# Ordering of the GpSimd memsets that zero the border of the padded convolution buffer

A Trainium2 kernel in raw Bass, reviewed for correctness before it was run.

## The reference

~~~python
import numpy as np
import jax
import jax.numpy as jnp
def _softmax(x, axis=-1):
    return jax.nn.softmax(x, axis=axis)
def _gelu(x):
    return jax.nn.gelu(x, approximate=True)
def _silu(x):
    return jax.nn.silu(x)
def _sigmoid(x):
    return jax.nn.sigmoid(x)
def _layernorm(x, axis=-1, eps=1e-5):
    m = jnp.mean(x, axis=axis, keepdims=True)
    v = jnp.var(x, axis=axis, keepdims=True)
    return (x - m) / jnp.sqrt(v + eps)
def _scatter_add(tgt, idx, src, axis=0):
    return tgt.at[idx].add(src)
def _segment_sum(src, seg, n):
    return jax.ops.segment_sum(src, seg, n)
kernel_name = 'mk_conv_preact_d2_conv_nchw256_67e2cb'
def setup_inputs(seed: int = 0):
    np.random.seed(seed)
    _w = jnp.asarray
    def _rec_inputs():
        import jax
        import jax.numpy as jnp
        _gk = jax.random.key(seed)
        x = -7.109e-05 + 0.9999 * jax.random.normal(jax.random.fold_in(_gk, 1), (16, 256, 128, 128), jnp.float32)
        return x
    x = _rec_inputs()
    def _L0_conv_setup():
        import jax, jax.numpy as jnp
        import numpy as np
        DIM_ACTIVE = 64
        C_LL = 16
        EPS = 1e-05
        def _haar_forward(x):
            xe = x[:, :, 0::2, :]
            xo = x[:, :, 1::2, :]
            l = xe + xo
            h = xe - xo
            ll = (l[..., 0::2] + l[..., 1::2]) * 0.5
            lh = (l[..., 0::2] - l[..., 1::2]) * 0.5
            hl = (h[..., 0::2] + h[..., 1::2]) * 0.5
            hh = (h[..., 0::2] - h[..., 1::2]) * 0.5
            return (ll, lh, hl, hh)
        def _ilv_w(a, b):
            return jnp.stack([a, b], axis=-1).reshape(a.shape[:-1] + (a.shape[-1] * 2,))
        def _ilv_h(a, b):
            B, C, Hh, W = a.shape
            return jnp.stack([a, b], axis=3).reshape(B, C, Hh * 2, W)
        def _haar_inverse(ll, lh, hl, hh, H, W):
            l = _ilv_w(ll + lh, ll - lh)
            h = _ilv_w(hl + hh, hl - hh)
            out = _ilv_h(l + h, l - h)
            return out[:, :, :H, :W] * 0.5
        def _dwconv(x, w, pad):
            return jax.lax.conv_general_dilated(x, w, window_strides=(1, 1), padding=pad, dimension_numbers=('NCHW', 'OIHW', 'NCHW'), feature_group_count=x.shape[1])
        key = jax.random.key(seed)
        ks = jax.random.split(key, 8)
        B, C, H, W = (16, 256, 128, 128)
        x = jax.random.normal(ks[0], (B, C, H, W), jnp.float32)
        w_ll = jax.random.normal(ks[1], (C_LL, 1, 3, 3), jnp.float32) * 0.1
        w_lh = jax.random.normal(ks[2], (C_LL, 1, 1, 3), jnp.float32) * 0.1
        w_hl = jax.random.normal(ks[3], (C_LL, 1, 3, 1), jnp.float32) * 0.1
        w_hh = jax.random.normal(ks[4], (C_LL, 1, 3, 3), jnp.float32) * 0.1
        bn_gamma = jnp.ones((C,), jnp.float32)
        bn_beta = jnp.zeros((C,), jnp.float32)
        bn_mean = jax.random.normal(ks[5], (C,), jnp.float32) * 0.1
        bn_var = jax.random.uniform(ks[6], (C,), jnp.float32) * 0.5 + 0.5
        return {'x': x, 'w_ll': w_ll, 'w_lh': w_lh, 'w_hl': w_hl, 'w_hh': w_hh, 'bn_gamma': bn_gamma, 'bn_beta': bn_beta, 'bn_mean': bn_mean, 'bn_var': bn_var}
    _L0_conv_all = _L0_conv_setup()
    _L0_conv_in = {k: v for k, v in _L0_conv_all.items() if k in ('w_ll', 'w_lh', 'w_hl', 'w_hh', 'bn_gamma', 'bn_beta', 'bn_mean', 'bn_var', )}
    del _L0_conv_all
    def _L1_conv_setup():
        import jax, jax.numpy as jnp
        import numpy as np
        IN_DIM, OUT_DIM, BW = (256, 256, 2)
        EPS = 0.001
        def _build_mask_eye(out_dim, in_dim, bw):
            m = np.zeros((out_dim, in_dim), np.float32)
            eye = np.zeros((out_dim, in_dim), np.float32)
            L = min(in_dim, out_dim)
            out_pos = np.linspace(0, out_dim - 1, L)
            in_pos = np.linspace(0, in_dim - 1, L)
            for k in range(L):
                o = int(round(float(out_pos[k])))
                i = int(round(float(in_pos[k])))
                m[max(0, o - bw):min(out_dim - 1, o + bw) + 1, max(0, i - bw):min(in_dim - 1, i + bw) + 1] = 1.0
                eye[o, i] = 1.0
            return (m, eye)
        key = jax.random.key(seed)
        kx, kp = jax.random.split(key)
        x = jax.random.normal(kx, (8, IN_DIM, 256, 256), dtype=jnp.float32)
        P = jax.random.normal(kp, (OUT_DIM, IN_DIM), dtype=jnp.float32)
        m, eye = _build_mask_eye(OUT_DIM, IN_DIM, BW)
        return {'x': x, 'P': P, 'mask': jnp.asarray(m), 'eye': jnp.asarray(eye)}
    _L1_conv_all = _L1_conv_setup()
    _L1_conv_in = {k: v for k, v in _L1_conv_all.items() if k in ('P', 'mask', 'eye', )}
    del _L1_conv_all
    return {
        "x": x,
        "L0_conv_w_ll": _L0_conv_in["w_ll"],
        "L0_conv_w_lh": _L0_conv_in["w_lh"],
        "L0_conv_w_hl": _L0_conv_in["w_hl"],
        "L0_conv_w_hh": _L0_conv_in["w_hh"],
        "L0_conv_bn_gamma": _L0_conv_in["bn_gamma"],
        "L0_conv_bn_beta": _L0_conv_in["bn_beta"],
        "L0_conv_bn_mean": _L0_conv_in["bn_mean"],
        "L0_conv_bn_var": _L0_conv_in["bn_var"],
        "L1_conv_P": _L1_conv_in["P"],
        "L1_conv_mask": _L1_conv_in["mask"],
        "L1_conv_eye": _L1_conv_in["eye"],
    }
def reference(x, L0_conv_w_ll, L0_conv_w_lh, L0_conv_w_hl, L0_conv_w_hh, L0_conv_bn_gamma, L0_conv_bn_beta, L0_conv_bn_mean, L0_conv_bn_var, L1_conv_P, L1_conv_mask, L1_conv_eye):
    import jax
    import jax.numpy as jnp
    def _L0_conv_ref(x, w_ll, w_lh, w_hl, w_hh, bn_gamma, bn_beta, bn_mean, bn_var):
        import jax, jax.numpy as jnp
        import numpy as np
        DIM_ACTIVE = 64
        C_LL = 16
        EPS = 1e-05
        def _haar_forward(x):
            xe = x[:, :, 0::2, :]
            xo = x[:, :, 1::2, :]
            l = xe + xo
            h = xe - xo
            ll = (l[..., 0::2] + l[..., 1::2]) * 0.5
            lh = (l[..., 0::2] - l[..., 1::2]) * 0.5
            hl = (h[..., 0::2] + h[..., 1::2]) * 0.5
            hh = (h[..., 0::2] - h[..., 1::2]) * 0.5
            return (ll, lh, hl, hh)
        def _ilv_w(a, b):
            return jnp.stack([a, b], axis=-1).reshape(a.shape[:-1] + (a.shape[-1] * 2,))
        def _ilv_h(a, b):
            B, C, Hh, W = a.shape
            return jnp.stack([a, b], axis=3).reshape(B, C, Hh * 2, W)
        def _haar_inverse(ll, lh, hl, hh, H, W):
            l = _ilv_w(ll + lh, ll - lh)
            h = _ilv_w(hl + hh, hl - hh)
            out = _ilv_h(l + h, l - h)
            return out[:, :, :H, :W] * 0.5
        def _dwconv(x, w, pad):
            return jax.lax.conv_general_dilated(x, w, window_strides=(1, 1), padding=pad, dimension_numbers=('NCHW', 'OIHW', 'NCHW'), feature_group_count=x.shape[1])
        B, C, H, W = x.shape
        xa = x[:, :DIM_ACTIVE]
        xp = x[:, DIM_ACTIVE:]
        a_ll = xa[:, :C_LL]
        a_lh = xa[:, C_LL:2 * C_LL]
        a_hl = xa[:, 2 * C_LL:3 * C_LL]
        a_hh = xa[:, 3 * C_LL:]
        z = jnp.zeros_like
        ll = _dwconv(_haar_forward(a_ll)[0], w_ll, ((1, 1), (1, 1)))
        p_ll = _haar_inverse(ll, z(ll), z(ll), z(ll), H, W)
        lh = _dwconv(_haar_forward(a_lh)[1], w_lh, ((0, 0), (1, 1)))
        p_lh = _haar_inverse(z(lh), lh, z(lh), z(lh), H, W)
        hl = _dwconv(_haar_forward(a_hl)[2], w_hl, ((1, 1), (0, 0)))
        p_hl = _haar_inverse(z(hl), z(hl), hl, z(hl), H, W)
        hh = _dwconv(_haar_forward(a_hh)[3], w_hh, ((1, 1), (1, 1)))
        p_hh = _haar_inverse(z(hh), z(hh), z(hh), hh, H, W)
        y = jnp.concatenate([p_ll, p_lh, p_hl, p_hh, xp], axis=1)
        inv = jax.lax.rsqrt(bn_var + EPS)
        scale = (bn_gamma * inv)[None, :, None, None]
        shift = (bn_beta - bn_gamma * bn_mean * inv)[None, :, None, None]
        return jax.nn.silu(y * scale + shift)
    def _L1_conv_ref(x, P, mask, eye):
        import jax, jax.numpy as jnp
        import numpy as np
        IN_DIM, OUT_DIM, BW = (256, 256, 2)
        EPS = 0.001
        def _build_mask_eye(out_dim, in_dim, bw):
            m = np.zeros((out_dim, in_dim), np.float32)
            eye = np.zeros((out_dim, in_dim), np.float32)
            L = min(in_dim, out_dim)
            out_pos = np.linspace(0, out_dim - 1, L)
            in_pos = np.linspace(0, in_dim - 1, L)
            for k in range(L):
                o = int(round(float(out_pos[k])))
                i = int(round(float(in_pos[k])))
                m[max(0, o - bw):min(out_dim - 1, o + bw) + 1, max(0, i - bw):min(in_dim - 1, i + bw) + 1] = 1.0
                eye[o, i] = 1.0
            return (m, eye)
        W = jax.nn.softplus(P) * mask + EPS * eye
        return jnp.einsum('oi,bihw->bohw', W, x)
    def _gn(v, G=32, eps=1e-5):
        B_, C_, H_, W_ = v.shape
        g = v.reshape(B_, G, C_ // G, H_, W_)
        m = jnp.mean(g, axis=(2, 3, 4), keepdims=True)
        s = jnp.var(g, axis=(2, 3, 4), keepdims=True)
        return ((g - m) / jnp.sqrt(s + eps)).reshape(v.shape)
    def _ln_c(v, eps=1e-6):
        m = jnp.mean(v, axis=1, keepdims=True)
        s = jnp.var(v, axis=1, keepdims=True)
        return (v - m) / jnp.sqrt(s + eps)
    def _ln_t(v, eps=1e-5):
        m = jnp.mean(v, axis=-1, keepdims=True)
        s = jnp.var(v, axis=-1, keepdims=True)
        return (v - m) / jnp.sqrt(s + eps)
    def _to_tokens(v):
        B_, C_, H_, W_ = v.shape
        return v.reshape(B_, C_, H_ * W_).transpose(0, 2, 1)
    def _from_tokens(t, like):
        B_, C_, H_, W_ = like.shape
        return t.transpose(0, 2, 1).reshape(B_, C_, H_, W_)
    x = x + _L0_conv_ref(_gn(x), L0_conv_w_ll, L0_conv_w_lh, L0_conv_w_hl, L0_conv_w_hh, L0_conv_bn_gamma, L0_conv_bn_beta, L0_conv_bn_mean, L0_conv_bn_var)
    x = x + _L1_conv_ref(_gn(x), L1_conv_P, L1_conv_mask, L1_conv_eye)
    return x
_drawn_inputs = setup_inputs
def setup_inputs(seed=0):
    import zlib
    import numpy as np
    out = dict(_drawn_inputs(seed))
    spreads = {'L0_conv_bn_gamma': (1.0, 0.2), 'L0_conv_bn_beta': (0.0, 0.1)}
    factors = {'L0_conv_w_ll': 2.983, 'L0_conv_w_lh': 4.815, 'L0_conv_w_hl': 4.546, 'L1_conv_eye': 200.0}
    for name, (base, spread) in spreads.items():
        noise = np.random.default_rng([zlib.crc32(name.encode()), seed]).standard_normal(out[name].shape)
        drawn = base * np.exp(spread * noise) if base else spread * noise
        out[name] = jnp.asarray(drawn.astype(out[name].dtype))
    for name, factor in factors.items():
        out[name] = (out[name] * factor).astype(out[name].dtype)
    return out
~~~

## The kernel before

This version failed with a data race:

~~~text
RaceCondition: Serialization hazard (Pool instruction with Q7 core 4 writing SBUF partitions 64-79 then Pool instruction with Q7 core 0 writing SBUF partitions 64-79): the earlier instruction is Pool instruction #6 and engine Pool is only synchronized with Pool instructions through #4 when the current instruction issues; two Q7 cores both reading, or both writing, the same 16 SBUF partitions at the same time can corrupt data and hang the Pool engine (seen on trn2 hardware). Make the Pool engine wait for the earlier instruction's completion before it issues the current one.
Earlier instruction:
I-12636 :  PL Memset out=[dt.float32@cpad_set+65:[[2640, 128], [66, 40]]] mode=Const constant=0 
Current instruction:
I-12638 :  PL Memset out=[dt.float32@cpad_set+171535:[[2640, 64], [1, 64]]] mode=Const constant=0  update:S[pads_zero]++1
~~~

~~~python
from contextlib import ExitStack
import concourse.bass as bass
import numpy as np
from concourse import mybir
F32 = mybir.dt.float32
BF16 = mybir.dt.bfloat16
I32 = mybir.dt.int32
ALU = mybir.AluOpType
ACT = mybir.ActivationFunctionType
AX = mybir.AxisListType
P = 128
BATCH, CHANNELS, HEIGHT, WIDTH = 16, 256, 128, 128
PIXELS = HEIGHT * WIDTH
ACTIVE = 64
KIND = ACTIVE // 4
ROWS = 8
CHUNK = ROWS * WIDTH
NQ = HEIGHT // ROWS
HALF = CHUNK // 2
GROUP = 8
QROWS, QW = ROWS // 2, WIDTH // 2
BLOCKS = NQ // 2
PAIRS = BLOCKS // 2
BROWS = 2 * QROWS
GN_EPS, BN_EPS, W_EPS = 1e-5, 1e-5, 1e-3
UNROLL = 4
ROW_OF = [10, 12, 14] + [1, 3, 5, 7, 9] + [11, 13, 15] + [0, 2, 4, 6, 8]
K_OF = [ROW_OF.index(q) for q in range(NQ)]
T1_ORDER = [k for i in range(5) for k in (3 + i, 11 + i)] + [k for i in range(3) for k in (i, 8 + i)]
SLOTS = 42
def slot(tile, k, image):
    n = image % UNROLL
    if tile == 0:
        if k < 3:
            return k
        if k < 8:
            return 3 + 4 * (k - 3) + n
        if k < 11:
            return 23 + 2 * (k - 8) + n % 2
        return 29 + 2 * (k - 11) + n % 2
    if k < 3:
        return 23 + 2 * k + (n + 1) % 2
    if k < 8:
        return 3 + 4 * (k - 3) + (n - 1) % 4
    if k < 11:
        return 39 + (k - 8)
    return 3 + 4 * (k - 11) + (n - 2) % 4
STATS_A, STATS_B = 4, 12
BN0_AT = [[0, 1, 2, 3], [4, 5, 6, 7], [8, 9, 10], [11, 12, 13], [14, 15]]
HAAR_AT = {0: [0, 1], 1: [2, 3], 2: [4, 5], 3: [6, 7, 8, 9], 4: [10, 11], 5: [12, 13], 6: [14, 15]}
BN1_AT = {5: [0], 6: [1, 2], 7: [3, 4], 8: [5, 6], 9: [7, 8], 10: [9, 10], 11: [11, 12], 12: [13, 14, 15]}
BLOCK_AT = {5 + b: b for b in range(BLOCKS)}
T1_AT = {13: range(0, 5), 14: range(5, 10), 15: range(10, 16)}
ACT_BOTH = 5
SQ_DVE0 = [3, 7, 11, 15]
SQ_DVE1 = [1, 3, 5, 7, 9, 11, 13, 15]
SQ_ACT0 = [q for q in range(NQ) if q not in SQ_DVE0]
SQ_ACT1 = [c for c in range(NQ) if c not in SQ_DVE1]
SQ_ACT = len(SQ_ACT0) + len(SQ_ACT1)
def build(nc, x, P_t, mask_t, eye_t, w_ll, w_lh, w_hl, w_hh, gamma, beta, mean, var, consts, out):
    x_d = x.rearrange("b c h w -> b c (h w)")
    out_d = out.rearrange("b c h w -> b c (h w)")
    nc.disable_value_cache = True
    with ExitStack() as ctx:
        def sb(name, shape, dt=F32):
            return ctx.enter_context(nc.sbuf_tensor(name, shape, dt))
        def sem(name):
            return ctx.enter_context(nc.semaphore(name))
        xs = sb("xs", [P, SLOTS, CHUNK])
        stage = sb("stage", [P, 2, 2, CHUNK])
        wt = sb("wt", [P, 2, CHANNELS])
        lhs = sb("lhs", [P, 2, 2, CHANNELS])
        bias = sb("bias", [P, 2, 2])
        cn = sb("cn", [P, 3 * P + 5])
        lv = sb("lv", [ACTIVE, QROWS, WIDTH])
        cpad = sb("cpad", [P, PAIRS, BROWS + 2, QW + 2])
        prod = sb("prod", [P, 2, BROWS, QW])
        u = sb("u", [P, PAIRS, BROWS, QW])
        junk_a = sb("junk_a", [P, CHUNK], BF16)
        junk_v = sb("junk_v", [P, CHUNK], BF16)
        bnst = sb("bnst", [P, 2, 2 * NQ, 6])
        sums = sb("sums", [P, 2, NQ])
        squares = sb("squares", [P, 2, NQ])
        st = sb("st", [P, 4])
        gs = sb("gs", [P, 4])
        sm = sb("sm", [P, 6, 4])
        rs = sb("rs", [P, 2, 2])
        rs2 = sb("rs2", [P, 2])
        rm2 = sb("rm2", [P, 2])
        pas = sb("pas", [P, 2, 2])
        acts = sb("acts", [P, 5])
        edge = sb("edge", [P, 9])
        edge_m = sb("edge_m", [P, 9])
        pt = sb("pt", [P, 2, 4])
        taps = sb("taps", [P, 9])
        bnp = sb("bnp", [P, 4, 3])
        bns = sb("bns", [P, 4])
        bsh = sb("bsh", [P, 3])
        ident, grp, grp_b = cn[:, 0:P], cn[:, P:2 * P], cn[:, 2 * P:3 * P]
        sign4, ll4 = cn[:, 3 * P:3 * P + 4], cn[:, 3 * P + 4:3 * P + 5]
        sign_h, sign_v = cn[:, 3 * P + 1:3 * P + 2], cn[:, 3 * P + 2:3 * P + 3]
        mm = [ctx.enter_context(nc.psum_tensor(f"mm{m}", [P, CHUNK], F32)) for m in range(2)]
        silu = ctx.enter_context(nc.psum_tensor("silu", [P, 2 * CHUNK], F32))
        x_in = [[sem(f"x{t}_in_{q}") for q in range(NQ)] for t in range(2)]
        params_in = sem("params_in")
        mm_done = sem("mm_done")
        emptied = [sem(f"emptied_{m}") for m in range(2)]
        stored = [[sem(f"stored_{m}_{i}") for i in range(2)] for m in range(2)]
        haar_done = sem("haar_done")
        prod_done = sem("prod_done")
        conv_done = sem("conv_done")
        edges_done = sem("edges_done")
        silu0_done = sem("silu0_done")
        silu1_done = sem("silu1_done")
        added = sem("added")
        squared = sem("squared")
        stats_in = sem("stats_in")
        stats_out = sem("stats_out")
        scales_ready = sem("scales_ready")
        lhs_ready = sem("lhs_ready")
        bias_mm = sem("bias_mm")
        bias_ready = sem("bias_ready")
        dve_step = sem("dve_step")
        setup_v = sem("setup_v")
        setup_a = sem("setup_a")
        pads_zero = sem("pads_zero")
        def chunk_of(t, k, image):
            return xs[:, slot(t, k, image), :]
        P_sb = stage[:, 0, 0, 0:512].rearrange("p (t o) -> p t o", t=2)
        mask_sb = stage[:, 0, 0, 512:1024].rearrange("p (t o) -> p t o", t=2)
        eye_sb = stage[:, 0, 1, 0:512].rearrange("p (t o) -> p t o", t=2)
        exp_sb = stage[:, 0, 1, 512:1024].rearrange("p (t o) -> p t o", t=2)
        abs_sb = stage[:, 1, 0, 0:512].rearrange("p (t o) -> p t o", t=2)
        block = ctx.enter_context(nc.Block())
        @block.sync
        def _(sp):
            def load(t, k, image, wrap):
                q = ROW_OF[k]
                sp.dma_start(chunk_of(t, k, wrap), x_d[image, t * P:(t + 1) * P, q * CHUNK:(q + 1) * CHUNK]) \
                    .then_inc(x_in[t][q], 16)
            def param(dst, src):
                sp.dma_start(dst, src, allow_slow_non_contiguous=True).then_inc(params_in, 16)
            def period(n, wrap, more, after):
                for s in range(NQ):
                    if s < 3 or s < 11 and more or s >= 11 and after:
                        if more:
                            sp.wait_ge(mm_done, n * 32 + (2 * s + 2))
                    if more and s < 3:
                        for q in (10 + 2 * s, 11 + 2 * s):
                            load(0, K_OF[q], n + 1, wrap + 1)
                    elif more and s < 11:
                        for i in (2 * (s - 3), 2 * (s - 3) + 1):
                            load(1, T1_ORDER[i], n + 1, wrap + 1)
                    elif after and s >= 11:
                        for q in (2 * (s - 11), 2 * (s - 11) + 1):
                            load(0, K_OF[q], n + 2, wrap + 2)
                    q = ROW_OF[s]
                    for m in range(2):
                        sp.wait_ge(emptied[m], n * NQ + (s + 1))
                        sp.dma_start(out_d[n, m * P:(m + 1) * P, q * CHUNK:(q + 1) * CHUNK],
                                     stage[:, m, s % 2, :]).then_inc(stored[m][s % 2], 16)
            for q in range(4):
                load(0, K_OF[q], 0, 0)
            for j, v in enumerate((gamma, beta, mean, var)):
                column = v.rearrange("(c o) -> c o", o=1)
                param(bnp[:, j, 0:1], column[0:P, :])
                param(bnp[:, j, 1:2], column[P:2 * P, :])
                param(bnp[0:ACTIVE, j, 2:3], column[0:ACTIVE, :])
                param(bnp[ACTIVE:P, j, 2:3], column[0:ACTIVE, :])
            param(cn[:, :], consts)
            sp.wait_ge(setup_v, 1)
            for lane in (0, ACTIVE):
                param(taps[lane:lane + KIND, :], w_ll.rearrange("c o h w -> c (o h w)"))
                param(taps[lane + KIND:lane + 2 * KIND, 3:6], w_lh.rearrange("c o h w -> c (o h w)"))
                param(taps[lane + 2 * KIND:lane + 3 * KIND, 1:8:3], w_hl.rearrange("c o h w -> c (o h w)"))
                param(taps[lane + 3 * KIND:lane + 4 * KIND, :], w_hh.rearrange("c o h w -> c (o h w)"))
            for dst, src in ((P_sb, P_t), (mask_sb, mask_t), (eye_sb, eye_t)):
                param(dst, src.rearrange("(t p) o -> p t o", p=P))
            for q in range(4, NQ):
                load(0, K_OF[q], 0, 0)
            for k in T1_ORDER:
                load(1, k, 0, 0)
            for q in range(10):
                load(0, K_OF[q], 1, 1)
            with sp.Fori(0, BATCH // UNROLL - 1) as turn:
                for c in range(UNROLL):
                    period(sp.snap(turn * UNROLL + c), c, True, True)
            for n in range(BATCH - UNROLL, BATCH):
                period(n, n % UNROLL, n + 1 < BATCH, n + 2 < BATCH)
            for m in range(2):
                for i in range(2):
                    sp.wait_ge(stored[m][i], 16 * BATCH * NQ // 2)
        PARAMS = 16 * (16 + 1 + 8 + 3)
        @block.tensor
        def _(pe):
            def group_stats(N, event, columns):
                pe.wait_ge(stats_in, N * 3 + (event + 1))
                if event == 0:
                    pe.matmul(silu[:, 2:4], grp_b, st[:, 0:2], start=True, stop=True)
                pe.matmul(silu[:, 0:columns], grp, st[:, 0:columns], start=True, stop=True) \
                    .then_inc(stats_out, 1)
            def layer2_ready(N, wrap):
                group_stats(N, 2, 4)
                pe.wait_ge(lhs_ready, N + 1)
                for m in range(2):
                    for t in range(2):
                        last = pe.matmul(silu[:, m:m + 1], wt[:, t, m * P:(m + 1) * P], rm2[:, t:t + 1],
                                         start=t == 0, stop=t == 1)
                last.then_inc(bias_mm, 1)
            def period(n, wrap, products, prepares):
                N = n + 1
                for s in range(NQ):
                    for m in range(2) if products else ():
                        if not (isinstance(n, int) and n * NQ + s == 0):
                            pe.wait_ge(emptied[m], n * NQ + s)
                        for h in range(2):
                            for t in range(2):
                                last = pe.matmul(mm[m][:, h * HALF:(h + 1) * HALF],
                                                 lhs[:, wrap % 2, t, m * P:(m + 1) * P],
                                                 xs[:, slot(t, s, wrap), h * HALF:(h + 1) * HALF],
                                                 start=t == 0, stop=t == 1)
                        last.then_inc(mm_done, 1)
                    if prepares and s == STATS_A:
                        group_stats(N, 0, 2)
                    if prepares and s == STATS_B:
                        group_stats(N, 1, 2)
                if prepares:
                    layer2_ready(N, wrap + 1)
            period(-1, -1, False, True)
            with pe.Fori(0, BATCH // UNROLL - 1) as turn:
                for c in range(UNROLL):
                    period(pe.snap(turn * UNROLL + c), c, True, True)
            for n in range(BATCH - UNROLL, BATCH):
                period(n, n % UNROLL, True, n + 1 < BATCH)
        @block.scalar
        def _(act):
            act.wait_ge(setup_v, 2)
            act.activation(exp_sb, abs_sb, ACT.Exp, scale=-1.0).then_inc(setup_a, 1)
            act.wait_ge(setup_a, 1)
            act.activation(abs_sb, exp_sb, ACT.Ln, bias=1.0).then_inc(setup_a, 1)
            def empty(n, wrap, s, m):
                act.wait_ge(mm_done, n * 32 + (2 * s + m + 1))
                if not (isinstance(n, int) and n == 0 and s < 2):
                    act.wait_ge(stored[m][s % 2], n * 128 + 16 * (s // 2))
                act.activation(stage[:, m, s % 2, :], mm[m][:, :], ACT.Identity,
                               bias=bias[:, wrap % 2, m:m + 1]).then_inc(emptied[m], 1)
            def square(N, wrap, t, i, turn):
                q = i if t == 0 else ROW_OF[T1_ORDER[i]]
                act.wait_ge(added, N * 32 + (16 * t + i + 1))
                if not (isinstance(N, int) and N == 0 and turn == 0):
                    act.wait_ge(squared, N * SQ_ACT + turn)
                act.activation(junk_a[:, :], chunk_of(t, K_OF[q], wrap), ACT.Square,
                               accum_out=squares[:, t, i:i + 1]).then_inc(squared, 1)
            def silu_block(N, wrap, b):
                if b == 0:
                    act.wait_ge(scales_ready, N * 2 + 1)
                else:
                    act.wait_ge(added, N * 32 + 2 * b)
                for j in range(2):
                    act.activation(silu[ACTIVE:P, j * CHUNK:(j + 1) * CHUNK],
                                   xs[ACTIVE:P, slot(0, K_OF[2 * b + j], wrap), :], ACT.Silu,
                                   scale=pas[ACTIVE:P, 0, 0:1], bias=pas[ACTIVE:P, 0, 1:2])
                lane = ACTIVE * (b % 2)
                pixels = silu[0:ACTIVE, :].rearrange("p (i a j b) -> p a b i j", a=2, j=QW, b=2)
                act.wait_ge(edges_done, N * PAIRS + (b // 2 + 1))
                for a in range(2):
                    for c in range(2):
                        j = 2 * a + c
                        last = act.activation(pixels[:, a, c, :, :], u[lane:lane + ACTIVE, b // 2, :, :], ACT.Silu,
                                              scale=acts[lane:lane + ACTIVE, j:j + 1],
                                              bias=acts[lane:lane + ACTIVE, 4:5])
                last.then_inc(silu0_done, 1)
            def silu_chunk(N, wrap, i):
                if i == 0:
                    act.wait_ge(scales_ready, N * 2 + 2)
                elif i >= 2:
                    act.wait_ge(added, N * 32 + (16 + i - 1))
                act.activation(silu[:, (i % 2) * CHUNK:(i % 2 + 1) * CHUNK], chunk_of(1, T1_ORDER[i], wrap), ACT.Silu,
                               scale=pas[:, 1, 0:1], bias=pas[:, 1, 1:2]).then_inc(silu1_done, 1)
            def period(n, wrap, products, prepares):
                N, wrap_n = n + 1, wrap + 1
                turn = 0
                if products:
                    act.wait_ge(bias_ready, n + 1)
                for s in range(NQ):
                    if prepares and s in BLOCK_AT:
                        silu_block(N, wrap_n, BLOCK_AT[s])
                    if prepares and s in T1_AT:
                        for i in T1_AT[s]:
                            silu_chunk(N, wrap_n, i)
                            if i == T1_AT[s][2] and products:
                                empty(n, wrap, s, 0)
                            if i - 2 in SQ_ACT1:
                                square(N, wrap_n, 1, i - 2, turn)
                                turn += 1
                    elif products:
                        empty(n, wrap, s, 0)
                    if products and (s < ACT_BOTH or not prepares):
                        empty(n, wrap, s, 1)
                    if prepares and s - 1 in BLOCK_AT:
                        for q in (2 * BLOCK_AT[s - 1], 2 * BLOCK_AT[s - 1] + 1):
                            if q in SQ_ACT0:
                                square(N, wrap_n, 0, q, turn)
                                turn += 1
                if prepares:
                    for i in (NQ - 2, NQ - 1):
                        if i in SQ_ACT1:
                            square(N, wrap_n, 1, i, turn)
                            turn += 1
                    assert turn == SQ_ACT
            period(-1, -1, False, True)
            with act.Fori(0, BATCH // UNROLL - 1) as turn:
                for c in range(UNROLL):
                    period(act.snap(turn * UNROLL + c), c, True, True)
            for n in range(BATCH - UNROLL, BATCH):
                period(n, n % UNROLL, True, n + 1 < BATCH)
        @block.gpsimd
        def _(pool):
            pool.memset(cpad[:, :, :, 0:1], 0.0)
            pool.memset(cpad[:, :, :, QW + 1:QW + 2], 0.0)
            pool.memset(cpad[0:ACTIVE, 0, 0, 1:QW + 1], 0.0)
            pool.memset(cpad[ACTIVE:P, PAIRS - 1, BROWS + 1, 1:QW + 1], 0.0).then_inc(pads_zero, 1)
            def convolve(N, pb, first):
                if pb == 0 and not first:
                    pool.wait_ge(silu0_done, N * BLOCKS)
                pool.wait_ge(haar_done, N * NQ + min(4 * pb + 5, NQ))
                pool.wait_ge(params_in, PARAMS)
                acc = u[:, pb, :, :]
                for tap in range(9):
                    dy, dx = tap // 3, tap % 3
                    c = cpad[:, pb, dy:dy + BROWS, dx:dx + QW]
                    dst = acc if tap == 0 else prod[:, tap % 2, :, :]
                    pool.tensor_scalar(dst, c, taps[:, tap:tap + 1], 0.0, ALU.mult, ALU.add).then_inc(prod_done, 1)
                    if tap:
                        pool.wait_ge(prod_done, N * 9 * PAIRS + (9 * pb + tap + 1))
                        last = pool.tensor_tensor(acc, acc, prod[:, tap % 2, :, :], ALU.add)
                last.then_inc(conv_done, 1)
            for pb in range(PAIRS):
                convolve(0, pb, True)
            with pool.Fori(1, BATCH) as N:
                for pb in range(PAIRS):
                    convolve(N, pb, False)
        @block.vector
        def _(dve):
            def small(chain, last):
                last.then_inc(chain[0], 1)
                chain[2] += 1
                dve.wait_ge(chain[0], chain[1] + chain[2])
            def rsqrt(chain, dst, nv, w, eps):
                a, b, i0, y, hv = (sm[:, j, 0:w] for j in range(1, 6))
                small(chain, dve.tensor_scalar(a, nv, -1.0, eps, ALU.mult, ALU.max))
                dve.tensor_scalar(hv, a, -0.5, None, ALU.mult)
                small(chain, dve.tensor_scalar(i0.bitcast(I32), a.bitcast(I32), 1, None, ALU.logical_shift_right))
                small(chain, dve.tensor_scalar(y.bitcast(I32), i0.bitcast(I32), -1.0, float(0x5F3759DF), ALU.mult, ALU.add))
                for step in range(3):
                    small(chain, dve.tensor_tensor(b, y, y, ALU.mult))
                    small(chain, dve.tensor_tensor(a, b, hv, ALU.mult))
                    small(chain, dve.scalar_tensor_tensor(out=dst if step == 2 else y, in0=a, scalar=1.5, in1=y,
                                                          op0=ALU.add, op1=ALU.mult))
            chain = [setup_v, 0, 0]
            small(chain, dve.memset(taps[:, :], 0.0))
            dve.wait_ge(params_in, PARAMS)
            small(chain, dve.scalar_tensor_tensor(out=abs_sb, in0=P_sb, scalar=-1.0, in1=P_sb, op0=ALU.mult, op1=ALU.max))
            dve.wait_ge(setup_a, 2)
            small(chain, dve.scalar_tensor_tensor(out=exp_sb, in0=P_sb, scalar=0.0, in1=abs_sb, op0=ALU.max, op1=ALU.add))
            small(chain, dve.tensor_tensor(P_sb, exp_sb, mask_sb, ALU.mult))
            small(chain, dve.scalar_tensor_tensor(out=wt[:, :, :], in0=eye_sb, scalar=W_EPS, in1=P_sb, op0=ALU.mult, op1=ALU.add))
            small(chain, dve.tensor_scalar(sm[:, 0, 0:3], bnp[:, 3, :], -1.0, -BN_EPS, ALU.mult, ALU.add))
            rsqrt(chain, sm[:, 0, 0:3], sm[:, 0, 0:3], 3, 0.0)
            small(chain, dve.tensor_tensor(bns[:, 0:3], sm[:, 0, 0:3], bnp[:, 0, :], ALU.mult))
            small(chain, dve.tensor_scalar(bns[:, 3:4], bns[:, 2:3], 0.25, None, ALU.mult))
            small(chain, dve.tensor_tensor(sm[:, 1, 0:3], bns[:, 0:3], bnp[:, 2, :], ALU.mult))
            small(chain, dve.tensor_tensor(bsh[:, :], bnp[:, 1, :], sm[:, 1, 0:3], ALU.subtract))
            by_row = taps[:, :].rearrange("p (y x) -> p y x", y=3)
            by_col = taps[:, :].rearrange("p (y x) -> p x y", y=3)
            small(chain, dve.tensor_reduce(sm[:, 2, 0:3], by_col, AX.X, ALU.add))
            small(chain, dve.tensor_reduce(sm[:, 3, 0:3], by_row, AX.X, ALU.add))
            small(chain, dve.tensor_reduce(sm[:, 4, 0:1], taps[:, :], AX.X, ALU.add))
            small(chain, dve.tensor_scalar(edge[:, 0:2], sm[:, 2, 0:3:2], ll4, None, ALU.mult))
            small(chain, dve.tensor_scalar(edge[:, 2:4], sm[:, 3, 0:3:2], ll4, None, ALU.mult))
            small(chain, dve.tensor_scalar(edge[:, 4:6], taps[:, 0:3:2], ll4, -1.0, ALU.mult, ALU.mult))
            small(chain, dve.tensor_scalar(edge[:, 6:8], taps[:, 6:9:2], ll4, -1.0, ALU.mult, ALU.mult))
            small(chain, dve.tensor_scalar(edge[:, 8:9], sm[:, 4, 0:1], ll4, None, ALU.mult))
            dve.wait_ge(pads_zero, 1)
            def bn(N, wrap, t, i, chain):
                q = i if t == 0 else ROW_OF[T1_ORDER[i]]
                dve.wait_ge(x_in[t][q], N * 16 + 16)
                for h in range(2):
                    last = dve.bn_stats(bnst[:, t, 2 * i + h, :], xs[:, slot(t, K_OF[q], wrap), h * HALF:(h + 1) * HALF])
                last.then_inc(dve_step, 1)
                chain[2] += 1
            def haar(N, wrap, q, chain, first):
                src = xs[0:ACTIVE, slot(0, K_OF[q], wrap), :].rearrange("p (i a w) -> p a i w", a=2, w=WIDTH)
                dve.wait_ge(x_in[0][q], N * 16 + 16)
                l = lv[:, :, :]
                small(chain, dve.scalar_tensor_tensor(out=l, in0=src[:, 1], scalar=sign_v[0:ACTIVE, :], in1=src[:, 0],
                                                      op0=ALU.mult, op1=ALU.add))
                pairs = l.rearrange("p i (j b) -> p b i j", b=2)
                b, row = q // 2, QROWS * (q % 2)
                lane = ACTIVE * (b % 2)
                def across(lane, pb, row, i, rows):
                    return dve.scalar_tensor_tensor(out=cpad[lane:lane + ACTIVE, pb, row:row + rows, 1:QW + 1],
                                                    in0=pairs[:, 1, i:i + rows, :], scalar=sign_h[0:ACTIVE, :],
                                                    in1=pairs[:, 0, i:i + rows, :], op0=ALU.mult, op1=ALU.add)
                if q == 0 and not first:
                    dve.wait_ge(conv_done, N * PAIRS)
                last = across(lane, b // 2, 1 + row, 0, QROWS)
                if q % 2 == 0 and b > 0:
                    last = across(ACTIVE - lane, (b - 1) // 2, BROWS + 1, 0, 1)
                if q % 2 == 1 and b < BLOCKS - 1:
                    last = across(ACTIVE - lane, (b + 1) // 2, 0, QROWS - 1, 1)
                last.then_inc(haar_done, 1)
            def layer1_in(t, chain):
                dve.wait_ge(dve_step, chain[1] + chain[2])
                dve.wait_ge(params_in, PARAMS)
                small(chain, dve.bn_aggr(st[:, 0:2], bnst[:, t, :, :].rearrange("p a b -> p (a b)")))
                dve.scalar_tensor_tensor(out=st[:, 1:2], in0=st[:, 0:1], scalar=st[:, 0:1], in1=st[:, 1:2],
                                         op0=ALU.mult, op1=ALU.add).then_inc(stats_in, 1)
            def group_rsqrt(N, event, columns, scale, dst, chain):
                dve.wait_ge(stats_out, N * 3 + (event + 1))
                small(chain, dve.tensor_scalar(gs[:, 0:columns], silu[:, 0:columns], scale, None, ALU.mult))
                m, sq, w = gs[:, 0:columns:2], gs[:, 1:columns:2], columns // 2
                small(chain, dve.tensor_tensor(sm[:, 0, 0:w], m, m, ALU.mult))
                small(chain, dve.scalar_tensor_tensor(out=sm[:, 1, 0:w], in0=sm[:, 0, 0:w], scalar=GN_EPS, in1=sq,
                                                      op0=ALU.subtract, op1=ALU.subtract))
                small(chain, dve.tensor_copy(sm[:, 0, 0:w], sm[:, 1, 0:w]))
                rsqrt(chain, dst, sm[:, 0, 0:w], w, GN_EPS)
            def layer1_out(N, t, chain):
                group_rsqrt(N, t, 4 if t == 0 else 2, 1.0, rs[:, t, 0:2 if t == 0 else 1], chain)
                small(chain, dve.tensor_tensor(pas[:, t, 0:1], rs[:, t, 0:1], bns[:, t:t + 1], ALU.mult))
                if t == 0:
                    dve.tensor_scalar(acts[:, 0:4], sign4, rs[:, 0, 1:2], bns[:, 3:4], ALU.mult, ALU.mult)
                    small(chain, dve.tensor_scalar(edge_m[:, :], edge[:, :], gs[:, 2:3], None, ALU.mult))
                    small(chain, dve.tensor_scalar(pt[:, 0, 0:1], edge_m[:, 8:9], rs[:, 0, 1:2], bns[:, 3:4], ALU.mult, ALU.mult))
                    dve.tensor_tensor(acts[:, 4:5], bsh[:, 2:3], pt[:, 0, 0:1], ALU.subtract)
                small(chain, dve.tensor_tensor(pt[:, t, 1:2], gs[:, 0:1], pas[:, t, 0:1], ALU.mult))
                dve.tensor_tensor(pas[:, t, 1:2], bsh[:, t:t + 1], pt[:, t, 1:2], ALU.subtract).then_inc(scales_ready, 1)
            def edges(N, pb, chain):
                def add(lanes, rows, cols, j):
                    v = u[lanes, pb, rows, cols]
                    return dve.tensor_scalar(v, v, edge_m[lanes, j:j + 1], None, ALU.add)
                dve.wait_ge(conv_done, N * PAIRS + (pb + 1))
                both, low, high = slice(0, P), slice(0, ACTIVE), slice(ACTIVE, P)
                left, right = slice(0, 1), slice(QW - 1, QW)
                add(both, slice(0, BROWS), left, 0)
                last = add(both, slice(0, BROWS), right, 1)
                if pb in (0, PAIRS - 1):
                    lanes, row, j = (low, slice(0, 1), 2) if pb == 0 else (high, slice(BROWS - 1, BROWS), 3)
                    small(chain, last)
                    small(chain, add(lanes, row, slice(0, QW), j))
                    add(lanes, row, left, 4 + 2 * (j - 2))
                    last = add(lanes, row, right, 5 + 2 * (j - 2))
                last.then_inc(edges_done, 1)
            def add_chunk(t, k, wrap, i, buffer):
                x1 = chunk_of(t, k, wrap)
                dve.scalar_tensor_tensor(out=x1, in0=x1, scalar=1.0, in1=silu[:, buffer * CHUNK:(buffer + 1) * CHUNK],
                                         op0=ALU.mult, op1=ALU.add, accum_out=sums[:, t, i:i + 1]).then_inc(added, 1)
            def square(N, wrap, t, i, chain):
                x1 = chunk_of(t, K_OF[i] if t == 0 else T1_ORDER[i], wrap)
                dve.wait_ge(added, N * 32 + (16 * t + i + 1))
                dve.tensor_tensor_reduce(junk_v[:, :], x1, x1, 1.0, 0.0, ALU.mult, ALU.add,
                                         squares[:, t, i:i + 1]).then_inc(dve_step, 1)
                chain[2] += 1
            def empty(n, wrap, s, m):
                dve.wait_ge(mm_done, n * 32 + (2 * s + m + 1))
                if not (isinstance(n, int) and n == 0 and s < 2):
                    dve.wait_ge(stored[m][s % 2], n * 128 + 16 * (s // 2))
                dve.tensor_scalar(stage[:, m, s % 2, :], mm[m][:, :], bias[:, wrap % 2, m:m + 1], None, ALU.add) \
                    .then_inc(emptied[m], 1)
            def layer2(N, wrap, chain):
                dve.wait_ge(dve_step, chain[1] + chain[2])
                dve.wait_ge(added, N * 32 + 32)
                dve.wait_ge(squared, N * SQ_ACT + SQ_ACT)
                dve.tensor_reduce(st[:, 0:4:2], sums[:, :, :], AX.X, ALU.add)
                dve.tensor_reduce(st[:, 1:4:2], squares[:, :, :], AX.X, ALU.add).then_inc(stats_in, 1)
                group_rsqrt(N, 2, 4, 1.0 / PIXELS, rs2[:, :], chain)
                dve.scalar_tensor_tensor(out=rm2[:, :], in0=gs[:, 0:4:2], scalar=-1.0, in1=rs2[:, :], op0=ALU.mult, op1=ALU.mult)
                for t in range(2):
                    own, other = slice(t * P, (t + 1) * P), slice((1 - t) * P, (2 - t) * P)
                    dve.scalar_tensor_tensor(out=lhs[:, wrap % 2, t, own], in0=wt[:, t, own], scalar=rs2[:, t:t + 1],
                                             in1=ident, op0=ALU.mult, op1=ALU.add)
                    last = dve.tensor_scalar(lhs[:, wrap % 2, t, other], wt[:, t, other], rs2[:, t:t + 1], None, ALU.mult)
                last.then_inc(lhs_ready, 1)
                dve.wait_ge(bias_mm, N + 1)
                dve.tensor_copy(bias[:, wrap % 2, :], silu[:, 0:2]).then_inc(bias_ready, 1)
            count = [None]
            def period(n, wrap, products, prepares):
                N, wrap_n = n + 1, wrap + 1
                first = isinstance(n, int) and n < 0
                chain = [dve_step, 0 if first else N * count[0] if prepares else 0, 0]
                for s in range(NQ):
                    if prepares:
                        if s < len(BN0_AT):
                            for q in BN0_AT[s]:
                                bn(N, wrap_n, 0, q, chain)
                        if s == STATS_A:
                            layer1_in(0, chain)
                        for q in HAAR_AT.get(s, ()):
                            haar(N, wrap_n, q, chain, first)
                        if s == STATS_A:
                            layer1_out(N, 0, chain)
                        for i in BN1_AT.get(s, ()):
                            bn(N, wrap_n, 1, i, chain)
                        if s in BLOCK_AT:
                            b = BLOCK_AT[s]
                            if b % 2 == 0:
                                edges(N, b // 2, chain)
                            dve.wait_ge(silu0_done, N * BLOCKS + (b + 1))
                            for j in range(2):
                                q = 2 * b + j
                                add_chunk(0, K_OF[q], wrap_n, q, j)
                                if q in SQ_DVE0:
                                    square(N, wrap_n, 0, q, chain)
                        if s == STATS_B:
                            layer1_in(1, chain)
                            layer1_out(N, 1, chain)
                    emptied_here = not products or not prepares or s < ACT_BOTH
                    for i in T1_AT.get(s, ()) if prepares else ():
                        dve.wait_ge(silu1_done, N * NQ + (i + 1))
                        add_chunk(1, T1_ORDER[i], wrap_n, i, i % 2)
                        if i - 1 in SQ_DVE1:
                            square(N, wrap_n, 1, i - 1, chain)
                        if i == T1_AT[s][2] and not emptied_here:
                            empty(n, wrap, s, 1)
                            emptied_here = True
                    if not emptied_here:
                        empty(n, wrap, s, 1)
                if prepares:
                    if NQ - 1 in SQ_DVE1:
                        square(N, wrap_n, 1, NQ - 1, chain)
                    layer2(N, wrap_n, chain)
                    assert count[0] in (None, chain[2])
                    count[0] = chain[2]
            period(-1, -1, False, True)
            with dve.Fori(0, BATCH // UNROLL - 1) as turn:
                for c in range(UNROLL):
                    period(dve.snap(turn * UNROLL + c), c, True, True)
            for n in range(BATCH - UNROLL, BATCH):
                period(n, n % UNROLL, True, n + 1 < BATCH)
def constants():
    p = np.arange(P)
    ident = np.eye(P, dtype=np.float32)
    grp = (p[:, None] // GROUP == p[None, :] // GROUP) / np.float32(GROUP)
    grp_b = (p[:, None] // GROUP == (p[None, :] % ACTIVE) // GROUP) / np.float32(GROUP)
    kind = (p % ACTIVE) // KIND
    sign_h = np.where(kind % 2 == 1, -1.0, 1.0)
    sign_v = np.where(kind >= 2, -1.0, 1.0)
    signs = np.stack([np.ones(P), sign_h, sign_v, sign_h * sign_v], axis=1)
    ll4 = np.where(kind == 0, 4.0, 0.0)[:, None]
    return np.concatenate([ident, grp, grp_b, signs, ll4], axis=1).astype(np.float32)
def kernel(x, L0_conv_w_ll, L0_conv_w_lh, L0_conv_w_hl, L0_conv_w_hh, L0_conv_bn_gamma, L0_conv_bn_beta,
           L0_conv_bn_mean, L0_conv_bn_var, L1_conv_P, L1_conv_mask, L1_conv_eye):
    import concourse.bacc as bacc
    from concourse.bass_utils import run_bass_kernel_spmd
    arrays = {
        "x": x,
        "P_t": np.ascontiguousarray(np.asarray(L1_conv_P).T),
        "mask_t": np.ascontiguousarray(np.asarray(L1_conv_mask).T),
        "eye_t": np.ascontiguousarray(np.asarray(L1_conv_eye).T),
        "w_ll": L0_conv_w_ll, "w_lh": L0_conv_w_lh, "w_hl": L0_conv_w_hl, "w_hh": L0_conv_w_hh,
        "gamma": L0_conv_bn_gamma, "beta": L0_conv_bn_beta, "mean": L0_conv_bn_mean, "var": L0_conv_bn_var,
        "consts": constants(),
    }
    nc = bacc.Bacc("TRN2", target_bir_lowering=False, num_devices=1, dynamic_dma_scratch_size=64)
    ins, feed = [], {}
    for name, a in arrays.items():
        a = np.ascontiguousarray(a)
        feed[f"in_{name}"] = a
        ins.append(nc.dram_tensor(f"in_{name}", a.shape, mybir.dt.from_np(a.dtype), kind="ExternalInput").ap())
    out = nc.dram_tensor("out_x2", (BATCH, CHANNELS, HEIGHT, WIDTH), F32, kind="ExternalOutput").ap()
    build(nc, *ins, out)
    r = run_bass_kernel_spmd(nc, [feed], core_ids=[0])
    return r.results[0]["out_x2"]
~~~

## The change

The kernel fuses GroupNorm, a Haar-domain depthwise convolution with BatchNorm and SiLU, a second GroupNorm and a banded channel-mixing matmul, pipelined over 16 images. GpSimd first zeroes the border of `cpad`, then runs the nine-tap convolution for each pair of blocks. This revision places `pool.drain()` around the two half-partition memsets. Each such memset then starts only after the earlier Pool writes have landed, so no two Q7 cores write the same partitions at once.

~~~diff
--- before.py
+++ after.py
@@ -317,9 +317,11 @@
         @block.gpsimd
         def _(pool):
             pool.memset(cpad[:, :, :, 0:1], 0.0)
             pool.memset(cpad[:, :, :, QW + 1:QW + 2], 0.0)
+            pool.drain()
             pool.memset(cpad[0:ACTIVE, 0, 0, 1:QW + 1], 0.0)
+            pool.drain()
             pool.memset(cpad[ACTIVE:P, PAIRS - 1, BROWS + 1, 1:QW + 1], 0.0).then_inc(pads_zero, 1)
             def convolve(N, pb, first):
                 if pb == 0 and not first:
                     pool.wait_ge(silu0_done, N * BLOCKS)
~~~

## The check

The check is the build for the chip, then a run in the instruction-level simulator with its race detector on. The run must end, and the outputs must be finite and agree with the reference within bounds. The ways it can end:

A. it passes
B. a data race: two accesses to the same memory (SBUF, PSUM or DRAM) that nothing orders, a PSUM bank conflict among them
C. a semaphore race: a wait that different increments can meet, or an increment or clear that is not ordered with a wait and can change what the wait sees
D. deadlock or hang: instructions wait on each other for ever, whether the build finds the cycle, the simulator stops, or the run times out
E. NaN or inf turns up in an output or on the way
F. wrong values: finite, but they differ from the reference by more than the check allows
G. a read of memory that was never written or still holds another tile's data, or an access out of bounds
H. the build refuses the kernel: no space, an operand or instruction that the hardware rules do not allow, or a check of the builder such as low-precision accumulation
I. the chip stops the program with an error

## The review, before the run

**Changed area.** The reported pair was the 128-partition memset of column `QW + 1`, where core 4 writes partitions 64-79, and the memset of `cpad[ACTIVE:P, ...]`, where core 0 writes them.

- The new order is memset, memset, drain, memset on 0:64, drain, memset on 64:128.
- The Trainium skill's PSUM page says a drain waits until the engine is fully idle. The first drain therefore closes the reported pair, and the same conflict with the first memset.
- The memset on `0:ACTIVE` starts at partition 0, so its core mapping matches that of the full memsets. The second drain is spare but harmless.
- This rests on the race detector treating a drain as Pool synchronising with itself. It deserves the least trust.

**After the last memset.** Core 0 wrote partitions 64-79, and core 4 reads them in the first `tensor_scalar` of `convolve`. The order is `.then_inc(pads_zero, 1)`, then `dve.wait_ge(pads_zero, 1)`, then `haar`, then `haar_done`, then the Pool wait for at least 5. This is closed. Every later Pool instruction covers all 128 partitions from 0, so the core mapping never shifts again.

**Pool convolution.**
- The wait on `prod_done` at `9 * pb + tap + 1` names the current `tensor_scalar`. That instruction was issued after the previous tap's `tensor_tensor`, so it also covers the read of `acc`.
- `prod[tap % 2]` is rewritten two taps later, behind the intervening wait.
- There are 36 increments per image, which matches `N * 9 * PAIRS`.
- `u` is reused after `silu0_done >= N * BLOCKS`.

**`cpad`.** Pair `pb` needs chunks 0 to 4pb+4, which is 4pb+5 increments, capped at 16. Chunk 4pb+5 writes only pair pb+1. The next image waits on `conv_done >= N * PAIRS`. Border columns 0 and 65 and the two outer halo rows are never rewritten.

**`xs` slots.** Loads for image n+1 were traced against PE step s.
- Tile 0 k=8 takes slot 23+(n+1)%2, freed by tile 1 k=0 at step 0.
- Tile 1 k=3 takes 3+n%4, freed by tile 0 k=3 at step 3.
- Tile 1 k=11 takes 3+(n-1)%4, freed by tile 1 k=3 at step 3.
- Tile 1 k=0 takes 23+n%2, freed at step 8.
- Tile 0 k=3 of image n+2 takes 3+(n+2)%4, freed by tile 1 k=11 at step 11.

All match the `mm_done` waits.

**PSUM.** `mm` takes four banks and `silu` four. The statistics matmuls share a `silu` bank with the activations. `scales_ready`, `stats_in` and `stats_out` separate the users. `silu_chunk` alternates two-bank halves behind `added`. In every image but the last, `emptied[1]` is raised by ACT for s<5 and by DVE afterwards, and the `mm_done` chain orders the two.

**Semaphore counts.**
- `params_in` receives 16+1+8+3 DMAs, and each wait is for the full total.
- `stored` gains 128 per image per semaphore, and the final 2048 matches.
- `dve_step` uses a per-image count that the build asserts is constant.
- Each `x_in` semaphore has one load in flight, because the next load follows the PE and DVE use of the previous one.

**Deadlock.**
- At s=4, `layer1_out` needs PE step 4, which needs only ACT's empties of steps 0-3.
- At s=12, event 1 needs the step-11 empties, which are already issued.
- In tile 1, ACT and DVE empty at the same loop index, with no cycle.
- A drain waits only for Pool's own memsets, which have no semaphore waits.

**DVE.** Statistics and scalar operands pass through `small` before use. `lv` is rewritten after `across` reads it with no wait, a same-engine write after read on an in-order queue. No DVE instruction has two SBUF tensor inputs that start in different quadrants.

**Values.** The Haar signs, the total factor 0.25, the edge and corner mean corrections, the duplicated lanes of `grp_b`, softplus as max(P,0)+ln(1+exp(-|P|)), and the residual through `ident` all agree with the reference. Three Newton steps suffice for the rsqrt seed. `taps`, `sums`, `squares`, `bnp` and `st` are fully written before they are read.

**Build.** The earlier version already reached the simulator, and the change allocates no memory.

Chances: A 84%, B 8%, C 1%, D 2%, E 1%, F 2%, G 0.5%, H 1%, I 0.5%.

Forecast: A

## The result

The version failed with a data race.

~~~text
RaceCondition: Single-core race (core 0)
WRITE(lv) without proper synchronization with prior op READ(lv) which is DVE instruction #41, but this WRITE is only synchronized with DVE instructions through #40.
Prior Instruction I-13156 : DVE TensorScalarPtr wait:S[dve_step]>=5 out=[dt.float32@cpad_set+67:[[2640, 64], [66, 4], [1, 64]]] in=[dt.float32@lv_set+1:[[512, 64], [2, 256]], dt.float32@cn_set+385:[[389, 64], [1, 1]], dt.float32@lv_set:[[512, 64], [2, 256]]] op0=AluOpType.mult reverse0=False op1=AluOpType.add reverse1=False apply_transpose=False is_tensor_scalar_addr=False is_scalar_tensor_tensor=True is_tensor_tensor_scan=False negate_second_output=False  update:S[haar_done]++1
Current Instruction I-13158 : DVE TensorScalarPtr wait:S[x0_in_1]>=16 out=[dt.float32@lv_set:[[512, 64], [1, 512]]] in=[dt.float32@xs_set+3200:[[43008, 64], [256, 4], [1, 128]], dt.float32@cn_set+386:[[389, 64], [1, 1]], dt.float32@xs_set+3072:[[43008, 64], [256, 4], [1, 128]]] op0=AluOpType.mult reverse0=False op1=AluOpType.add reverse1=False apply_transpose=False is_tensor_scalar_addr=False is_scalar_tensor_tensor=True is_tensor_tensor_scan=False negate_second_output=False  update:S[dve_step]++1
~~~

## The repair

A later version passed the same check. Against the failing version:

~~~diff
--- before.py
+++ after.py
@@ -152,6 +152,8 @@
                         for i in (2 * (s - 3), 2 * (s - 3) + 1):
                             load(1, T1_ORDER[i], n + 1, wrap + 1)
                     elif after and s >= 11:
+                        if s == 11:
+                            sp.wait_ge(scales_ready, n * 2 + 3)
                         for q in (2 * (s - 11), 2 * (s - 11) + 1):
                             load(0, K_OF[q], n + 2, wrap + 2)
                     q = ROW_OF[s]
@@ -180,6 +182,7 @@
                 load(0, K_OF[q], 0, 0)
             for k in T1_ORDER:
                 load(1, k, 0, 0)
+            sp.wait_ge(scales_ready, 1)
             for q in range(10):
                 load(0, K_OF[q], 1, 1)
             with sp.Fori(0, BATCH // UNROLL - 1) as turn:
@@ -394,6 +397,8 @@
             def haar(N, wrap, q, chain, first):
                 src = xs[0:ACTIVE, slot(0, K_OF[q], wrap), :].rearrange("p (i a w) -> p a i w", a=2, w=WIDTH)
                 dve.wait_ge(x_in[0][q], N * 16 + 16)
+                if q or not first:
+                    dve.wait_ge(haar_done, N * NQ + q)
                 l = lv[:, :, :]
                 small(chain, dve.scalar_tensor_tensor(out=l, in0=src[:, 1], scalar=sign_v[0:ACTIVE, :], in1=src[:, 0],
                                                       op0=ALU.mult, op1=ALU.add))
~~~

## Which parts matter

Each of these was run through the same check:

- only the part of the repair at lines 155 to 155 (from `for q in (2 * (s - 11), 2 * (s - 11) + 1):`) of the failing version: failed with a data race, as before
- only the part of the repair at lines 183 to 183 (from `for q in range(10):`) of the failing version: failed with a data race, as before
- only the part of the repair at lines 397 to 397 (from `l = lv[:, :, :]`) of the failing version: failed with a semaphore race ("SemaphoreRace: DVE (I-13164) waits for semaphore $104 x0_in_4 >= 16, which can be met by SP (I-85) (incremented it to 16) and also by SP (I-117) (incremented it to 32): on hardware the wait may pass after either.")
- the repair without its part at lines 155 to 155 (from `for q in (2 * (s - 11), 2 * (s - 11) + 1):`) of the failing version: passed the check
- the repair without its part at lines 183 to 183 (from `for q in range(10):`) of the failing version: failed with a semaphore race ("SemaphoreRace: DVE (I-13200) waits for semaphore $104 x0_in_4 >= 16, which can be met by SP (I-85) (incremented it to 16) and also by SP (I-117) (incremented it to 32): on hardware the wait may pass after either.")
- the repair without its part at lines 397 to 397 (from `l = lv[:, :, :]`) of the failing version: failed with a data race, as before

## Why

**The fault.** `lv` is a single scratch tile, shared by every call of `haar`. Each call writes `lv`, waits for that write through `small`, and then reads it in `across`:

- Write: `small(chain, dve.scalar_tensor_tensor(out=l, in0=src[:, 1], ...))`
- Read: `last = across(lane, b // 2, 1 + row, 0, QROWS)`, ending in `last.then_inc(haar_done, 1)`

Only Pool waits on `haar_done`. When the next call writes `lv` again, its only wait is `dve.wait_ge(x_in[0][q], N * 16 + 16)`. That wait concerns the load, not the earlier read.

**How the message comes about.** In the first period, `HAAR_AT[0]` is `[0, 1]`.

- `BN0_AT[0]` has four `bn` calls, which raise `dve_step` to 4. The `lv` write for q=0 raises it to 5.
- The prior instruction carries `wait:S[dve_step]>=5` and writes `cpad_set+67`, which is row 1, column 1 of pair 0 (66 + 1). It is `across` for q=0. That wait proves instruction #40, the `lv` write, finished.
- The current instruction waits for `S[x0_in_1]>=16` and reads `xs_set+3072`. `K_OF[1]` is 3, slot 3, and 3 × 1024 = 3072, so this is the `lv` write for q=1.
- Nothing in between waits for #41, so DVE is "only synchronized with DVE instructions through #40".

The diff does not touch these lines. The earlier version had the same code and was stopped at the Pool memsets first. The drains are unchanged in the passing version.

**The repair at line 397.** `if q or not first: dve.wait_ge(haar_done, N * NQ + q)` cures the data race. `haar` runs in q order with one `haar_done` increment per call, so the value N·16+q means the previous call's last `across` has completed. The repair without this part fails with the data race as before.

**The repair at line 183.** Line 397 alone gets past the data race and exposes a second, separate fault: a semaphore race on `x0_in_4`.

- SP queues image 0's loads and then `load(0, K_OF[q], 1, 1)` for ten chunks with no wait between.
- From image 0 q=4 to image 1 q=4 there are 12 + 16 + 4 = 32 loads, which is I-85 to I-117.
- The two loads go to different slots (33 and 34), so nothing else separates them.
- `sp.wait_ge(scales_ready, 1)` holds image 1 back until `layer1_out(0, 0)`. That follows every `bn` wait of tile 0 and the `haar` waits through q=11, and only q 0..9 are loaded. The cure is real. The repair without it fails with the semaphore race.

**The repair at line 155.** It is not needed for this check, since the repair without it passes. At s=11 SP already waits for `mm_done` at n·32+24. PE's step 11 follows `group_stats(N, 0, 2)`, which waits for `layer1_in(0)`. DVE reaches `layer1_in(0)` after all tile-0 `bn` calls and `haar` 0 to 9.

**Not settled.** The runs do not show why the detector named `x0_in_4` rather than a lower q. They also do not show how many other pairs of `haar` calls would have been reported.

## On a chip

Nothing shown settles whether the `lv` race does harm: the Trainium skill's page "VectorE: DVE Perf Modes" measures stale data for a same-engine read after write without a semaphore, but gives no measurement of a write after a read, which is the case here. The semaphore race behind it is a real danger: the tool says the wait may pass after either load, and the skill's page "DMA: Bandwidth & Descriptors" reports stale data observed on trn2 when two DMAs in flight share a semaphore.

## The review in hindsight

The review found the exact hazard and dismissed it: "`lv` is rewritten after `across` reads it with no wait, a same-engine write after read on an in-order queue." It assumed that issue order on DVE counts as completion order, and no line of code supports that. The kernel argues the other way: `small` follows dependent DVE operations with a wait on DVE's own semaphore, so order between consecutive DVE instructions is not taken for granted. Listing which instruction each DVE self-wait covers, from `across` at q=0 to the `lv` write at q=1, shows that none covers the read.

A second step was also wrong: "Each `x_in` semaphore has one load in flight, because the next load follows the PE and DVE use of the previous one." The conclusion holds in `period`, though not everywhere for the stated reason: at s >= 11, for example, the load for image n+2 is not held behind PE's use of image n+1, but it follows DVE's waits on that semaphore for image n+1. The conclusion fails in the start-up code, where `for q in range(10): load(0, K_OF[q], 1, 1)` follows image 0's loads with no wait.

The place named as least trustworthy, the drain, held: the passing version keeps it unchanged.

## What to carry to other kernels

In a hand-synchronised kernel, check for each reuse of a scratch tile that a wait or an explicit drain orders the new write behind every earlier reader, even when reader and writer are on the same engine; name the semaphore value or the drain that proves it. When a fix removes the first reported race, look through the untouched code for the next one, because each run here reported a single failure: a data race and then a semaphore race lay behind it. Check start-up loads separately from the steady loop: if nothing holds the second load on a semaphore back until the first load's count has been waited for, the wait for that count can be ambiguous even when the loads fill different slots.
